# A change to a kernel

A Trainium2 kernel in raw Bass. Each change is traced through the code before it is run; then its result is given, and at the end why.

## The inputs

The reference program's inputs, by name, type and shape:

~~~text
x: float32 [8, 128, 512]
itok_B_6_15: int32 [8]
itok_B_0_15: int32 [8]
itok_B_9_3973: int32 [8]
itok_B_1_7: int32 [8]
L0_cond_base_weight: float32 [512, 512]
L0_cond_base_bias: float32 [512]
L0_cond_lora_A_w: float32 [32, 16, 512]
L0_cond_lora_B_w: float32 [32, 512, 16]
L1_cond_weight: float32 [16, 512, 512]
L2_cond_conv_w: float32 [1, 1, 5]
L3_cond_weight: float32 [512, 512]
L3_cond_bias: float32 [512]
L3_cond_lora_a_weights: float32 [8, 16, 512]
L3_cond_lora_b_weights: float32 [8, 512, 16]
L3_cond_scaling_factors: float32 [8]
~~~

## The kernel

This version passes the check below. Parts that the changes do not touch are left out, as marked.

~~~python
from contextlib import ExitStack
import concourse.bass as bass
from concourse import mybir
from concourse.alu_op_type import AluOpType as ALU
ACT = mybir.ActivationFunctionType
F32 = mybir.dt.float32
F32R = mybir.dt.float32r
I32 = mybir.dt.int32
P = 128
B, S, D = 8, 128, 512
C = D // P
R = 16
TAPS = 5
HALO = (TAPS - 1) // 2
G = 32
LOW = 3 * G
GROUP = 4
WARM_UPS = 7
DMA = 16
def layers_kernel(nc, xT, len_dram, id0, id1, id3, w0T, bias0, ab0, w1T, conv_w, w3T, bias3, ab3, out):
    ctx = ExitStack()
    with ctx:
        def sb(name, shape, dt=F32):
            return ctx.enter_context(nc.sbuf_tensor(name, shape, dt))
        def sem(name):
            return ctx.enter_context(nc.semaphore(name))
        def sems(name, n):
            return [sem(f"{name}_{k}") for k in range(n)]
        x_raw = [sb(f"x_raw_{g}", [P, GROUP, C, S]) for g in range(2)]
        x_hi = [sb(f"x_hi_{g}", [P, C, D], F32R) for g in range(2)]
        x_lo = [sb(f"x_lo_{g}", [P, C, D], F32R) for g in range(2)]
        w0_raw, w0_hi, w0_lo = sb("w0_raw", [P, C, D]), sb("w0_hi", [P, C, D], F32R), sb("w0_lo", [P, C, D], F32R)
# ... lines 33 to 43 left out
        def rows_in(home, k):
            names = "c n" if len(home.shape) == 3 else "b c n"
            return home.ap().rearrange(f"p {names} -> p ({names})")[:, k * AB0:(k + 1) * AB0]
# ... lines 47 to 60 left out
        row_sum, gate, gate_plus_1 = sb("row_sum", [P, B]), sb("gate", [P, B]), sb("gate_plus_1", [P, B])
        zero = sb("zero", [P, 1])
        bank = [ctx.enter_context(nc.psum_tensor(f"bank_{k}", [P, D], F32)) for k in range(8)]
        ps_l0 = [[bank[0], bank[1], bank[2], bank[3]], [bank[4], bank[5], bank[7], bank[0]]]
        ps_low = bank[6]
        ps_l1, ps_l3 = [bank[1], bank[2]], [bank[3], bank[7]]
        ps_x2T, ps_conv = bank[4], bank[5]
        x_first_loaded, x_second_loaded, x_rest_loaded = sems("x_first_loaded", 2), sem("x_second_loaded"), sem("x_rest_loaded")
        x_pair_loaded, w0_first_loaded = sems("x_pair_loaded", 2), sem("w0_first_loaded")
        w0_loaded, w3_loaded = sems("w0_loaded", C), sems("w3_loaded", C)
        w1_loaded = [sems(f"w1_half_{k}_loaded", 4) for k in range(2)]
        ab0_loaded, ab3_loaded = sems("ab0_loaded", B), sems("ab3_loaded", 2)
        ids_loaded, bias0_loaded, bias3_loaded = sem("ids_loaded"), sem("bias0_loaded"), sem("bias3_loaded")
        taps_and_lengths_loaded = sem("taps_and_lengths_loaded")
        stored = sems("stored", 2)
        zero_ready, warm_up_ready = sem("zero_ready"), sem("warm_up_ready")
        identity_zeroed, identity_ready, position_ready = sem("identity_zeroed"), sem("identity_ready"), sem("position_ready")
        length_ready, inv_length_ready, band_step = sem("length_ready"), sem("inv_length_ready"), sem("band_step")
        x_first_hi_ready, x_first_lo_ready = sem("x_first_hi_ready"), sem("x_first_lo_ready")
        w0_first_hi_ready, w0_first_lo_ready = sem("w0_first_hi_ready"), sem("w0_first_lo_ready")
        x_hi_ready, x_lo_ready = sem("x_hi_ready"), sem("x_lo_ready")
        w0_plus_i, w0_hi_ready, w0_lo_ready = sem("w0_plus_i"), sem("w0_hi_ready"), sem("w0_lo_ready")
        w3_plus_i, w3_hi_ready, w3_lo_ready = sem("w3_plus_i"), sem("w3_hi_ready"), sem("w3_lo_ready")
# ... lines 84 to 87 left out
        low0_done, h0_hi_ready, h0_lo_ready, l0_done = sem("low0_done"), sem("h0_hi_ready"), sem("h0_lo_ready"), sem("l0_done")
        low3_done, h3_hi_ready, h3_lo_ready, l3_done = sem("low3_done"), sem("h3_hi_ready"), sem("h3_lo_ready"), sem("l3_done")
        x1T_hi_ready, x1T_lo_ready = sem("x1T_hi_ready"), sem("x1T_lo_ready")
        l1_done, x2_ready = sem("l1_done"), sem("x2_ready")
        x2T_done, x2T_hi_ready, x2T_lo_ready = sem("x2T_done"), sem("x2T_hi_ready"), sem("x2T_lo_ready")
        row_sum_ready, conv_done, gate_ready, gate_plus_ready = sem("row_sum_ready"), sem("conv_done"), sem("gate_ready"), sem("gate_plus_ready")
        x4_ready = sem("x4_ready")
        A_COLS, B_COLS = slice(0, C * R), slice(C * R, C * R + D)
        HALVES = [slice(k * D // 2, (k + 1) * D // 2) for k in range(2)]
        PAIRS = [slice(2 * k, 2 * k + 2) for k in range(2)]
        def tokens(j):
            return slice(j * S, (j + 1) * S)
        def half_of(w, half):
            return w[:, 2 * half:2 * half + 2, :]
        def diagonals(w, half):
            flat = w[:, :, :].rearrange("p c n -> p (c n)")
            first, column = ((0, 0), (768, 512))[half]
            return flat[:, first:first + 1280].rearrange("p (k n) -> p k n", k=2)[:, :, column:column + P]
        def store(eng, b, cols):
            eng.dma_start(out[b, :, cols], x4[b % 2][:, cols]).then_inc(stored[b % 2], DMA)
        def x_chunk(g, c):
            return x_raw[g][:, :, c, :]
        def by_batch(x, c):
            return x[:, c, :].rearrange("p (b s) -> p b s", b=GROUP)
        block = ctx.enter_context(nc.Block())
        @block.sync
        def _(sp):
            def load_chunk(w_raw, w_dram, c, loaded):
                sp.dma_start(w_raw[:, c, :], w_dram[:, c * D:(c + 1) * D]).then_inc(loaded[c], DMA)
            def load_x_chunks(first, end, batches, loaded):
                sp.dma_start(x_raw[0][:, batches, first:end, :].rearrange("p b c s -> p b (c s)"),
                             xT[batches, :, first * S:end * S].rearrange("b p n -> p b n")).then_inc(loaded, DMA)
            def load_ab0(b):
                which = sp.value_load(ids[0:1, 0, b:b + 1], min_val=0, max_val=ab0.shape[0] - 1)
                if b == 4:
                    sp.wait_ge(x_lo_ready, C)
                if b == 5:
                    sp.wait_ge(w0_lo_ready, C)
                sp.dma_start(ab0_raw[b], ab0[bass.ds(which, 1), :, :].rearrange("b p n -> (b p) n")).then_inc(ab0_loaded[b], DMA)
            def load_ab3(b):
# ... lines 128 to 132 left out
            def load_w1(b):
                which = sp.value_load(ids[0:1, 1, b:b + 1], min_val=0, max_val=w1T.shape[0] - 1)
                if b == 1:
                    sp.wait_ge(x_lo_ready, 2 * C)
                if b == 2:
                    sp.wait_ge(a0_lo_ready, 5)
                    sp.wait_ge(b0_lo_ready, 5)
                if b == 3:
                    sp.wait_ge(a0_lo_ready, B)
                    sp.wait_ge(b0_lo_ready, B)
                for half in range(2):
                    if b >= 4:
                        sp.wait_ge(w1_lo_ready, 2 * (b - 4) + half + 1)
                    sp.dma_start(half_of(w1_raw[b % 4], half),
                                 w1T[bass.ds(which, 1), :, half * 2 * D:(half + 1) * 2 * D].rearrange("b p (c n) -> (b p) c n", c=2)).then_inc(w1_loaded[half][b % 4], DMA)
            sp.dma_start(w0_raw[:, 0, HALVES[1]], w0T[:, HALVES[1]]).then_inc(w0_first_loaded, DMA)
            load_x_chunks(0, 1, PAIRS[0], x_first_loaded[0])
            load_x_chunks(0, 1, PAIRS[1], x_first_loaded[1])
            sp.dma_start(w0_raw[:, 0, HALVES[0]], w0T[:, HALVES[0]]).then_inc(w0_loaded[0], DMA)
            load_chunk(w0_raw, w0T, 1, w0_loaded)
            load_x_chunks(1, 2, slice(0, GROUP), x_second_loaded)
            load_chunk(w0_raw, w0T, 2, w0_loaded)
            load_x_chunks(2, C, slice(0, GROUP), x_rest_loaded)
            load_chunk(w0_raw, w0T, 3, w0_loaded)
            for k in range(2):
                sp.dma_start(x_raw[1][:, 2 * k:2 * k + 2, :, :].rearrange("p b c s -> p b (c s)"),
                             xT[GROUP + 2 * k:GROUP + 2 * k + 2, :, :].rearrange("b p n -> p b n")).then_inc(x_pair_loaded[k], DMA)
            sp.wait_ge(ids_loaded, 3 * DMA)
            for b in range(GROUP):
# ... lines 162 to 188 left out
        def _(pool):
            def add_identity(w_raw, c, loaded, done):
                diagonal = w_raw[:, c, c * P:(c + 1) * P]
                pool.wait_ge(loaded, DMA)
                nc.gpsimd.tensor_tensor(diagonal, diagonal, identity, ALU.add).then_inc(done, 1)
            def split_a3(b):
                a_in = ab3_raw[:, b % 2, A_COLS].rearrange("p (c r) -> p c r", c=C)
                a_hi, a_lo = a3_cat[:, b % 2, :, :, 0, :], a3_cat[:, b % 2, :, :, 1, :]
                pool.wait_ge(ab3_loaded[b % 2], DMA * (b // 2 + 1))
                if b > 0:
                    pool.wait_ge(a3_lo_ready, b)
                nc.gpsimd.tensor_tensor(a_scaled[:, :, :], a_in, ab3_raw[:, b % 2, C * R + D:].unsqueeze(2).broadcast_to([P, C, R]),
                                        ALU.mult).then_inc(a3_scaled, 1)
                pool.wait_ge(a3_scaled, b + 1)
                a_in = a_scaled[:, :, :].unsqueeze(2).broadcast_to([P, C, 2, R])
                if b >= 2:
                    pool.wait_ge(l3_done, b - 1)
                nc.gpsimd.tensor_tensor(a_hi, a_in, zero[:, :].unsqueeze(2).unsqueeze(3).broadcast_to([P, C, 2, R]), ALU.add).then_inc(a3_hi_ready, 1)
                pool.wait_ge(a3_hi_ready, b + 1)
                nc.gpsimd.tensor_tensor(a_lo, a_in, a_hi.bitcast(F32), ALU.subtract).then_inc(a3_lo_ready, 1)
            def lower_b3(b):
                b_lo = b3_cat[0:G, b % 2, :]
                pool.wait_ge(b3_hi_ready, b + 1)
                nc.gpsimd.tensor_tensor(b_lo, ab3_raw[0:G, b % 2, B_COLS], b_lo.bitcast(F32), ALU.subtract).then_inc(b3_lo_ready, 1)
            def add_identity_w1(b):
                for half in range(2):
                    d = diagonals(w1_raw[b % 4], half)
                    pool.wait_ge(w1_loaded[half][b % 4], DMA * (b // 4 + 1))
                    nc.gpsimd.tensor_tensor(d, d, identity.unsqueeze(1).broadcast_to([P, 2, P]), ALU.add).then_inc(w1_plus_i, 1)
            nc.gpsimd.memset(identity_halo[:, :], 0.0).then_inc(identity_zeroed, 1)
            pool.wait_ge(identity_zeroed, 1)
            nc.gpsimd.affine_select(out=identity_halo[:, :], in_=identity_halo[:, :], compare_op=ALU.not_equal, fill=1.0,
                                    base=HALO, pattern=[[-1, P + 2 * HALO]], channel_multiplier=1).then_inc(identity_ready, 1)
            pool.wait_ge(zero_ready, 1)
            pool.wait_ge(identity_ready, 1)
            for c in range(C):
                add_identity(w0_raw, c, w0_loaded[c], w0_plus_i)
            pool.dma_start(conv_taps[:, :], conv_w.partition_broadcast(P)).then_inc(taps_and_lengths_loaded, DMA)
            pool.dma_start(length_int[:, :], len_dram.partition_broadcast(P)).then_inc(taps_and_lengths_loaded, DMA)
            pool.dma_start(bias0_cols[:, :], bias0.rearrange("o (c p) -> p (o c)", p=P), allow_slow_non_contiguous=True).then_inc(bias0_loaded, DMA)
            nc.gpsimd.iota(position[:, :], pattern=[[1, D]], base=0, channel_multiplier=0,
                           allow_small_or_imprecise_dtypes=True).then_inc(position_ready, 1)
            for b in range(2):
                add_identity_w1(b)
            for c in range(C):
                add_identity(w3_raw, c, w3_loaded[c], w3_plus_i)
            split_a3(0)
            add_identity_w1(2)
            lower_b3(0)
            for b in range(B - 1):
                if b + 3 < B:
                    add_identity_w1(b + 3)
                split_a3(b + 1)
                lower_b3(b + 1)
        @block.scalar
        def _(act):
            def raise_x(g, c):
                if g == 0 and c == 1:
                    act.wait_ge(x_second_loaded, DMA)
                if g == 0 and c == 2:
                    act.wait_ge(x_rest_loaded, DMA)
                if g == 1 and c == 0:
                    for k in range(2):
                        act.wait_ge(x_pair_loaded[k], DMA)
                nc.scalar.copy(by_batch(x_hi[g], c), x_chunk(g, c)).then_inc(x_hi_ready, 1)
            def raise_w0(c):
                act.wait_ge(w0_plus_i, c + 1)
                nc.scalar.copy(w0_hi[:, c, :], w0_raw[:, c, :]).then_inc(w0_hi_ready, 1)
            def raise_w0_first():
                act.wait_ge(w0_first_loaded, DMA)
                nc.scalar.copy(w0_hi[:, 0, HALVES[1]], w0_raw[:, 0, HALVES[1]]).then_inc(w0_first_hi_ready, 1)
                act.wait_ge(w0_plus_i, 1)
                nc.scalar.copy(w0_hi[:, 0, HALVES[0]], w0_raw[:, 0, HALVES[0]]).then_inc(w0_hi_ready, 1)
            def raise_w3(c):
                act.wait_ge(w3_plus_i, c + 1)
                nc.scalar.copy(w3_hi[:, c, :], w3_raw[:, c, :]).then_inc(w3_hi_ready, 1)
            def raise_w1(b, half):
                act.wait_ge(w1_plus_i, 2 * b + half + 1)
                if b == 1:
                    act.wait_ge(low0_done, 1)
                if b in (2, 3):
                    act.wait_ge(low0_done, 2)
                if b >= 4:
                    act.wait_ge(l1_done, b - 3)
                nc.scalar.copy(half_of(w1_hi[b % 4], half), half_of(w1_raw[b % 4], half)).then_inc(w1_hi_ready, 1)
            def raise_a0(b):
                act.wait_ge(ab0_loaded[b], DMA)
                nc.scalar.copy(a0_cat[:, b, :, :, 0, :], ab0_raw[b][:, A_COLS].rearrange("p (c r) -> p c r", c=C).unsqueeze(2).broadcast_to([P, C, 2, R])).then_inc(a0_hi_ready, 1)
            def raise_b0(b):
                nc.scalar.copy(b0_cat[:, b, :], ab0_raw[b][0:LOW, B_COLS]).then_inc(b0_hi_ready, 1)
            def raise_b3(b):
                act.wait_ge(ab3_loaded[b % 2], DMA * (b // 2 + 1))
                if b >= 2:
                    act.wait_ge(l3_done, b - 1)
                nc.scalar.copy(b3_cat[:, b % 2, :], ab3_raw[0:LOW, b % 2, B_COLS]).then_inc(b3_hi_ready, 1)
            def raise_h0(g):
                act.wait_ge(low0_done, g + 1)
                if g == 1:
                    act.wait_ge(l0_done, C)
                nc.scalar.copy(h0_cat[0:2 * G, :], ps_low[0:2 * G, :]).then_inc(h0_hi_ready, 1)
            def raise_h3(b):
                act.wait_ge(low3_done, b + 1)
                if b > 0:
                    act.wait_ge(l3_done, b)
                nc.scalar.copy(h3_cat[0:2 * G, :], ps_low[0:2 * G, 0:S]).then_inc(h3_hi_ready, 1)
            def raise_x1T(g, oc):
                act.wait_ge(l0_done, C * g + oc + 1)
                if g == 0 and oc == 0:
                    act.wait_ge(bias0_loaded, DMA)
                nc.scalar.activation(x1T_hi[g][:, oc, :], ps_l0[g][oc][:, :], ACT.Identity,
                                     bias=bias0_cols[:, oc:oc + 1]).then_inc(x1T_hi_ready, 1)
            def copy_x2(b):
                act.wait_ge(l1_done, b + 1)
                if b < 2:
                    act.wait_ge(w3_lo_ready, C)
                else:
                    act.wait_ge(x2T_done, b - 1)
                    act.wait_ge(row_sum_ready, b - 1)
                nc.scalar.copy(x2[b % 2], ps_l1[b % 2][:, :]).then_inc(x2_ready, 1)
            def raise_x2T(b):
                act.wait_ge(x2T_done, b + 1)
                if b >= 2:
                    act.wait_ge(l3_done, b - 1)
                nc.scalar.copy(x2T_hi[:, b % 2, :], ps_x2T[:, :]).then_inc(x2T_hi_ready, 1)
            def gate_rows(b):
                act.wait_ge(conv_done, b + 1)
                if b == 0:
                    act.wait_ge(inv_length_ready, 1)
                nc.scalar.activation(gate[:, b:b + 1], ps_conv[:, b:b + 1], ACT.Sigmoid, scale=inv_length[:, b:b + 1]).then_inc(gate_ready, 1)
            act.wait_ge(zero_ready, 1)
            nc.scalar.activation(gate[:, 0:1], zero[:, :], ACT.Sigmoid)
            for n, which in enumerate((id0, id1, id3)):
                act.dma_start(ids[:, n, :], which[:, :]).then_inc(ids_loaded, DMA)
            raise_w0_first()
            for c in range(1, C):
                raise_w0(c)
                raise_x(0, c)
            for c in range(C):
                raise_x(1, c)
            for b in range(GROUP):
                raise_a0(b)
            for b in range(GROUP):
                raise_b0(b)
            for b in range(GROUP, B):
                raise_a0(b)
                raise_b0(b)
            raise_h0(0)
            for oc in range(C):
                raise_x1T(0, oc)
            for b in range(2):
                for half in range(2):
                    raise_w1(b, half)
            for c in range(C):
                raise_w3(c)
            raise_h0(1)
            raise_x1T(1, 0)
            copy_x2(0)
            for oc in range(1, C):
                raise_x1T(1, oc)
            raise_b3(0)
            for b in range(B):
                raise_x2T(b)
                if b + 2 < B:
                    raise_w1(b + 2, 0)
                gate_rows(b)
                if b + 1 < B:
                    copy_x2(b + 1)
                raise_h3(b)
                if b + 2 < B:
                    raise_w1(b + 2, 1)
                if b + 1 < B:
                    raise_b3(b + 1)
            act.wait_ge(x4_ready, B)
            store(act, B - 1, HALVES[0])
        @block.vector
        def _(dve):
            def subtract(out_, full, hi):
                return nc.vector.tensor_tensor(out_, full, hi.bitcast(F32), ALU.subtract)
            def raise_x_first(k):
                dve.wait_ge(x_first_loaded[k], DMA)
                nc.vector.tensor_copy(by_batch(x_hi[0], 0)[:, PAIRS[k], :], x_chunk(0, 0)[:, PAIRS[k], :]).then_inc(x_first_hi_ready, 1)
            def lower_x_first(k):
                dve.wait_ge(x_first_hi_ready, k + 1)
                subtract(by_batch(x_lo[0], 0)[:, PAIRS[k], :], x_chunk(0, 0)[:, PAIRS[k], :],
                         by_batch(x_hi[0], 0)[:, PAIRS[k], :]).then_inc((x_first_lo_ready, x_lo_ready)[k], 1)
            def lower_w0_first(cols, hi_ready, lo_ready):
                dve.wait_ge(hi_ready, 1)
                subtract(w0_lo[:, 0, cols], w0_raw[:, 0, cols], w0_hi[:, 0, cols]).then_inc(lo_ready, 1)
            def lower_x(g, c):
                dve.wait_ge(x_hi_ready, C * g + c)
                subtract(by_batch(x_lo[g], c), x_chunk(g, c), by_batch(x_hi[g], c)).then_inc(x_lo_ready, 1)
            def lower_a0(b):
                a_in = ab0_raw[b][:, A_COLS].rearrange("p (c r) -> p c r", c=C).unsqueeze(2).broadcast_to([P, C, 2, R])
                dve.wait_ge(a0_hi_ready, b + 1)
                subtract(a0_cat[:, b, :, :, 1, :], a_in, a0_cat[:, b, :, :, 0, :]).then_inc(a0_lo_ready, 1)
            def lower_b0(b):
                dve.wait_ge(b0_hi_ready, b + 1)
                subtract(b0_cat[0:G, b, :], ab0_raw[b][0:G, B_COLS], b0_cat[0:G, b, :]).then_inc(b0_lo_ready, 1)
            def lower_w0(c):
                dve.wait_ge(w0_hi_ready, c + 1)
                subtract(w0_lo[:, c, :], w0_raw[:, c, :], w0_hi[:, c, :]).then_inc(w0_lo_ready, 1)
            def lower_w3(c):
                dve.wait_ge(w3_hi_ready, c + 1)
                subtract(w3_lo[:, c, :], w3_raw[:, c, :], w3_hi[:, c, :]).then_inc(w3_lo_ready, 1)
            def lower_w1(b, half):
                dve.wait_ge(w1_hi_ready, 2 * b + half + 1)
                subtract(half_of(w1_lo[b % 4], half), half_of(w1_raw[b % 4], half), half_of(w1_hi[b % 4], half)).then_inc(w1_lo_ready, 1)
            def lower_h0(g):
                dve.wait_ge(h0_hi_ready, g + 1)
                subtract(h0_cat[2 * G:LOW, :], ps_low[G:2 * G, :], h0_cat[G:2 * G, :]).then_inc(h0_lo_ready, 1)
            def lower_h3(b):
                dve.wait_ge(h3_hi_ready, b + 1)
                subtract(h3_cat[2 * G:LOW, :], ps_low[G:2 * G, 0:S], h3_cat[G:2 * G, :]).then_inc(h3_lo_ready, 1)
            def lower_x1T(g, oc):
                dve.wait_ge(x1T_hi_ready, C * g + oc + 1)
                nc.vector.scalar_tensor_tensor(out=x1T_lo[g][:, oc, :], in0=ps_l0[g][oc][:, :], scalar=bias0_cols[:, oc:oc + 1],
                                               in1=x1T_hi[g][:, oc, :].bitcast(F32), op0=ALU.add, op1=ALU.subtract).then_inc(x1T_lo_ready, 1)
            def lower_x2T(b):
                dve.wait_ge(x2T_hi_ready, b + 1)
                subtract(x2T_lo[:, b % 2, :], ps_x2T[:, :], x2T_hi[:, b % 2, :]).then_inc(x2T_lo_ready, 1)
            def sum_x2(b):
                dve.wait_ge(x2_ready, b + 1)
                if b == 0:
                    dve.wait_ge(position_ready, 1)
                    dve.wait_ge(length_ready, 1)
                else:
                    dve.wait_ge(row_sum_ready, b)
                nc.vector.scalar_tensor_tensor(out=masked[:, :], in0=position[:, :], scalar=length[:, b:b + 1], in1=x2[b % 2],
                                               op0=ALU.is_lt, op1=ALU.mult, accum_out=row_sum[:, b:b + 1]).then_inc(row_sum_ready, 1)
            def open_gate(b):
                dve.wait_ge(gate_ready, b + 1)
                nc.vector.tensor_scalar(gate_plus_1[:, b:b + 1], gate[:, b:b + 1], 1.0, None, ALU.add).then_inc(gate_plus_ready, 1)
            def result(b, cols):
                dve.wait_ge(gate_plus_ready, b + 1)
                dve.wait_ge(l3_done, b + 1)
                if b == 0:
                    dve.wait_ge(bias3_loaded, DMA)
                    dve.wait_ge(w3_lo_ready, C)
                if b >= 2:
                    dve.wait_ge(stored[b % 2], DMA * (b // 2))
                nc.vector.scalar_tensor_tensor(out=x4[b % 2][:, cols], in0=ps_l3[b % 2][:, cols], scalar=gate_plus_1[:, b:b + 1], in1=bias3_rows[:, cols],
                                               op0=ALU.mult, op1=ALU.add).then_inc(x4_ready, 1)
            def make_band():
                for t in range(TAPS):
                    ones_at = identity_halo[:, t:t + P]
                    if t == 0:
                        nc.vector.tensor_scalar(band[:, :], ones_at, conv_taps[:, 0:1], None, ALU.mult).then_inc(band_step, 1)
                    else:
                        dve.wait_ge(band_step, t)
                        nc.vector.scalar_tensor_tensor(out=band[:, :], in0=ones_at, scalar=conv_taps[:, t:t + 1], in1=band[:, :],
                                                       op0=ALU.mult, op1=ALU.add).then_inc(band_step, 1)
            nc.vector.memset(zero[:, :], 0.0).then_inc(zero_ready, 1)
            nc.vector.memset(h0_cat[:, 0:P].bitcast(F32), 0.0).then_inc(warm_up_ready, 1)
            raise_x_first(0)
            lower_x_first(0)
            raise_x_first(1)
            lower_w0_first(HALVES[1], w0_first_hi_ready, w0_first_lo_ready)
            lower_x_first(1)
            lower_w0_first(HALVES[0], w0_hi_ready, w0_lo_ready)
            for c in range(1, C):
                lower_x(0, c)
                lower_w0(c)
            for c in range(C):
                lower_x(1, c)
            for b in range(GROUP):
# ... lines 454 to 457 left out
            lower_b0(GROUP)
            for b in range(GROUP + 1, B):
                lower_a0(b)
            dve.wait_ge(taps_and_lengths_loaded, 2 * DMA)
            nc.vector.tensor_copy(length[:, :], length_int[:, :]).then_inc(length_ready, 1)
            dve.wait_ge(identity_ready, 1)
            make_band()
            dve.wait_ge(length_ready, 1)
            nc.vector.reciprocal(inv_length[:, :], length[:, :]).then_inc(inv_length_ready, 1)
            lower_h0(0)
            for b in range(GROUP + 1, B):
                lower_b0(b)
            for oc in range(C):
                lower_x1T(0, oc)
            for b in range(2):
                for half in range(2):
                    lower_w1(b, half)
            lower_w3(0)
            lower_h0(1)
            for c in range(1, C):
                lower_w3(c)
            for oc in range(2):
                lower_x1T(1, oc)
            sum_x2(0)
            for oc in range(2, C):
                lower_x1T(1, oc)
            for b in range(B):
                if 0 < b < B - 1:
                    result(b - 1, slice(0, D))
                lower_x2T(b)
                if b == B - 1:
                    result(b - 1, slice(0, D))
                if b + 2 < B:
                    lower_w1(b + 2, 0)
                open_gate(b)
                if b + 1 < B:
                    sum_x2(b + 1)
                lower_h3(b)
                if b + 2 < B:
                    lower_w1(b + 2, 1)
            for cols in HALVES:
                result(B - 1, cols)
        @block.tensor
        def _(pe):
            def layer0_first_chunk():
                for k in range(2):
                    rows = slice(2 * k * S, (2 * k + 2) * S)
                    pe.wait_ge(x_first_hi_ready, k + 1)
                    if k == 0:
                        pe.wait_ge(w0_first_hi_ready, 1)
                    for oc in (2, 3):
                        nc.tensor.matmul(ps_l0[0][oc][:, rows], w0_hi[:, 0, oc * P:(oc + 1) * P], x_hi[0][:, 0, rows], start=(k == 0), stop=False)
                    pe.wait_ge((x_first_lo_ready, x_lo_ready)[k], 1)
                    for oc in (2, 3):
                        nc.tensor.matmul(ps_l0[0][oc][:, rows], w0_hi[:, 0, oc * P:(oc + 1) * P], x_lo[0][:, 0, rows], start=False, stop=False)
                    if k == 0:
                        pe.wait_ge(w0_first_lo_ready, 1)
                    for oc in (2, 3):
                        nc.tensor.matmul(ps_l0[0][oc][:, rows], w0_lo[:, 0, oc * P:(oc + 1) * P], x_hi[0][:, 0, rows], start=False, stop=False)
                pe.wait_ge(w0_hi_ready, 1)
                for oc in (1, 0):
                    nc.tensor.matmul(ps_l0[0][oc][:, :], w0_hi[:, 0, oc * P:(oc + 1) * P], x_hi[0][:, 0, :], start=True, stop=False)
                    nc.tensor.matmul(ps_l0[0][oc][:, :], w0_hi[:, 0, oc * P:(oc + 1) * P], x_lo[0][:, 0, :], start=False, stop=False)
                pe.wait_ge(w0_lo_ready, 1)
                for oc in (1, 0):
                    nc.tensor.matmul(ps_l0[0][oc][:, :], w0_lo[:, 0, oc * P:(oc + 1) * P], x_hi[0][:, 0, :], start=False, stop=False)
            def layer0_chunk(c):
                pe.wait_ge(x_hi_ready, c)
                pe.wait_ge(w0_hi_ready, c + 1)
                for oc in range(C):
                    nc.tensor.matmul(ps_l0[0][oc][:, :], w0_hi[:, c, oc * P:(oc + 1) * P], x_hi[0][:, c, :], start=False, stop=False)
                pe.wait_ge(x_lo_ready, c + 1)
                for oc in range(C):
                    nc.tensor.matmul(ps_l0[0][oc][:, :], w0_hi[:, c, oc * P:(oc + 1) * P], x_lo[0][:, c, :], start=False, stop=False)
                pe.wait_ge(w0_lo_ready, c + 1)
                for oc in range(C):
                    nc.tensor.matmul(ps_l0[0][oc][:, :], w0_lo[:, c, oc * P:(oc + 1) * P], x_hi[0][:, c, :], start=False, stop=False)
            def layer0_column(oc):
                for c in range(C):
                    if oc == 0:
                        pe.wait_ge(x_lo_ready, C + c + 1)
                    if oc == 3 and c == 0:
                        pe.wait_ge(x1T_lo_ready, 1)
                    ps, rows = ps_l0[1][oc][:, :], slice(oc * P, (oc + 1) * P)
                    nc.tensor.matmul(ps, w0_hi[:, c, rows], x_hi[1][:, c, :], start=(c == 0), stop=False)
                    nc.tensor.matmul(ps, w0_hi[:, c, rows], x_lo[1][:, c, :], start=False, stop=False)
                    nc.tensor.matmul(ps, w0_lo[:, c, rows], x_hi[1][:, c, :], start=False, stop=False)
            def low_rank0(g):
                if g == 1:
                    pe.wait_ge(h0_lo_ready, 1)
                for j in range(GROUP):
                    pe.wait_ge(a0_lo_ready, GROUP * g + j + 1)
                    for c in range(C):
                        a = a0_cat[:, GROUP * g + j, c, :, :, :].rearrange("p g k r -> p (g k r)")
                        for k, part in enumerate((x_hi[g], x_lo[g])):
                            last = nc.tensor.matmul(ps_low[0:2 * G, tokens(j)], a, part[:, c, tokens(j)],
                                                    start=(c == 0 and k == 0), stop=(c == C - 1 and k == 1))
                last.then_inc(low0_done, 1)
            def add_low_rank0(g):
                pe.wait_ge(h0_lo_ready, g + 1)
                for oc in range(C):
                    for j in range(GROUP):
# ... lines 560 to 564 left out
            def layer1(b, after_first):
# ... lines 566 to 569 left out
                if b == GROUP:
                    pe.wait_ge(x1T_lo_ready, 2 * C)
                if b >= 2:
                    pe.wait_ge(x2_ready, b - 1)
# ... lines 574 to 583 left out
            def transpose_x2(b):
                pe.wait_ge(x2_ready, b + 1)
                if b == 0:
                    pe.wait_ge(x1T_lo_ready, C + 1)
                else:
                    pe.wait_ge(x2T_lo_ready, b)
                for c in range(C):
                    last = nc.tensor.transpose(ps_x2T[:, c * P:(c + 1) * P], x2[b % 2][:, c * P:(c + 1) * P], identity)
                last.then_inc(x2T_done, 1)
            def convolve(b):
                pe.wait_ge(row_sum_ready, b + 1)
                if b == 0:
                    pe.wait_ge(band_step, TAPS)
                    pe.wait_ge(x1T_lo_ready, C + 2)
                else:
                    pe.wait_ge(gate_ready, b)
                nc.tensor.matmul(ps_conv[:, b:b + 1], band[:, :], row_sum[:, b:b + 1], start=True, stop=True).then_inc(conv_done, 1)
            def layer3(b, between):
                ps, hi, lo = ps_l3[b % 2][:, :], x2T_hi[:, b % 2, :], x2T_lo[:, b % 2, :]
                pe.wait_ge(x2T_hi_ready, b + 1)
                if b == 1:
                    pe.wait_ge(x1T_lo_ready, C + 3)
                if b >= 2:
                    pe.wait_ge(x4_ready, b - 1)
                for c in range(C):
                    if b == 0:
                        pe.wait_ge(w3_lo_ready, c + 1)
                    nc.tensor.matmul(ps, hi[:, tokens(c)], w3_hi[:, c, :], start=(c == 0), stop=False)
                    nc.tensor.matmul(ps, hi[:, tokens(c)], w3_lo[:, c, :], start=False, stop=False)
                    if c == 0:
                        convolve(b)
                    if c == 1:
                        low_rank3(b, hi, lo)
                between()
                for c in range(C):
                    nc.tensor.matmul(ps, lo[:, tokens(c)], w3_hi[:, c, :], start=False, stop=False)
                pe.wait_ge(b3_lo_ready, b + 1)
                pe.wait_ge(h3_lo_ready, b + 1)
                nc.tensor.matmul(ps, h3_cat[:, :], b3_cat[:, b % 2, :], start=False, stop=True).then_inc(l3_done, 1)
            def low_rank3(b, hi, lo):
                pe.wait_ge(a3_lo_ready, b + 1)
                pe.wait_ge(x2T_lo_ready, b + 1)
                if b == 0:
                    pe.wait_ge(h0_lo_ready, 2)
                else:
                    pe.wait_ge(h3_lo_ready, b)
                for c in range(C):
                    a = a3_cat[:, b % 2, c, :, :, :].rearrange("p g k r -> p (g k r)")
                    for k, part in enumerate((hi, lo)):
                        last = nc.tensor.matmul(ps_low[0:2 * G, 0:S], a, part[:, tokens(c)], start=(c == 0 and k == 0), stop=(c == C - 1 and k == 1))
                last.then_inc(low3_done, 1)
            pe.wait_ge(warm_up_ready, 1)
            for _ in range(WARM_UPS):
                nc.tensor.matmul(bank[6][:, :], h0_cat[:, 0:P], h0_cat[:, 0:P].unsqueeze(1).broadcast_to([LOW, C, P]), start=True, stop=True)
            layer0_first_chunk()
            for c in range(1, C):
                layer0_chunk(c)
            layer0_column(0)
            low_rank0(0)
# ... lines 643 to 655 left out
def kernel(**inputs):
# ... lines 657 to 660 left out
    def row(a):
        return a.reshape(1, -1)
    def features_first(w):
        *lead, rows, _ = w.shape
        w = w.reshape(*lead, rows, C, P)
        k = len(lead)
        return w.transpose(*range(k), k + 2, k + 1, k).reshape(*lead, P, C * rows)
    def low_rank(a, b, *scales):
        n = a.shape[0]
        b = np.tile(b.transpose(0, 2, 1), (1, LOW // R, 1))
        b = np.concatenate([b, np.zeros((n, P - LOW, D), b.dtype)], axis=1)
        return np.concatenate([features_first(a), b, *(np.tile(s.reshape(n, 1, 1), (1, P, 1)) for s in scales)], axis=2)
# ... lines 673 to 689 left out
    for name, a in laid_out.items():
        a = np.ascontiguousarray(a)
        arrays[f"{name}_dram"] = a
        args.append(nc.dram_tensor(f"{name}_dram", a.shape, mybir.dt.from_np(a.dtype), kind="ExternalInput").ap())
    out = nc.dram_tensor("out_dram", (B, S, D), F32, kind="ExternalOutput").ap()
# ... lines 695 to 698 left out
~~~

## The check

Each version is built for the chip and then run in the instruction-level simulator with its race detector on. The run must end, and the outputs must be finite and agree with the reference within bounds. A version can fail by a data race, a semaphore race, a deadlock, NaN or inf, wrong values, a read of memory that it has not written, or a refusal by the build. The simulator fills memory that was never written with NaN and refuses most reads of bytes that still belong to an earlier tile.

## Change 1, to the kernel above

~~~diff
--- before.py
+++ after.py
@@ -61,13 +61,13 @@
         row_sum, gate, gate_plus_1 = sb("row_sum", [P, B]), sb("gate", [P, B]), sb("gate_plus_1", [P, B])
         zero = sb("zero", [P, 1])
         bank = [ctx.enter_context(nc.psum_tensor(f"bank_{k}", [P, D], F32)) for k in range(8)]
-        ps_l0 = [[bank[0], bank[1], bank[2], bank[3]], [bank[4], bank[5], bank[7], bank[0]]]
+        ps_l0 = [[bank[0], bank[1], bank[2], bank[3]], [bank[4], bank[7], bank[5], bank[0]]]
         ps_low = bank[6]
         ps_l1, ps_l3 = [bank[1], bank[2]], [bank[3], bank[7]]
-        ps_x2T, ps_conv = bank[4], bank[5]
-        x_first_loaded, x_second_loaded, x_rest_loaded = sems("x_first_loaded", 2), sem("x_second_loaded"), sem("x_rest_loaded")
+        ps_x2T, ps_conv = bank[4], bank[6][:, D - B:D]
+        x_first_loaded, x_rest_loaded = sems("x_first_loaded", 2), sems("x_rest_loaded", 2)
         x_pair_loaded, w0_first_loaded = sems("x_pair_loaded", 2), sem("w0_first_loaded")
-        w0_loaded, w3_loaded = sems("w0_loaded", C), sems("w3_loaded", C)
+        w0_loaded, w3_loaded = sems("w0_loaded", C - 1), sems("w3_loaded", C)
         w1_loaded = [sems(f"w1_half_{k}_loaded", 4) for k in range(2)]
         ab0_loaded, ab3_loaded = sems("ab0_loaded", B), sems("ab3_loaded", 2)
         ids_loaded, bias0_loaded, bias3_loaded = sem("ids_loaded"), sem("bias0_loaded"), sem("bias3_loaded")
@@ -76,7 +76,7 @@
         zero_ready, warm_up_ready = sem("zero_ready"), sem("warm_up_ready")
         identity_zeroed, identity_ready, position_ready = sem("identity_zeroed"), sem("identity_ready"), sem("position_ready")
         length_ready, inv_length_ready, band_step = sem("length_ready"), sem("inv_length_ready"), sem("band_step")
-        x_first_hi_ready, x_first_lo_ready = sem("x_first_hi_ready"), sem("x_first_lo_ready")
+        x_half_hi_ready, x_half_lo_ready = sem("x_half_hi_ready"), sem("x_half_lo_ready")
         w0_first_hi_ready, w0_first_lo_ready = sem("w0_first_hi_ready"), sem("w0_first_lo_ready")
         x_hi_ready, x_lo_ready = sem("x_hi_ready"), sem("x_lo_ready")
         w0_plus_i, w0_hi_ready, w0_lo_ready = sem("w0_plus_i"), sem("w0_hi_ready"), sem("w0_lo_ready")
@@ -120,7 +120,8 @@
             def load_ab0(b):
                 which = sp.value_load(ids[0:1, 0, b:b + 1], min_val=0, max_val=ab0.shape[0] - 1)
                 if b == 4:
-                    sp.wait_ge(x_lo_ready, C)
+                    sp.wait_ge(x_half_lo_ready, 4)
+                    sp.wait_ge(x_lo_ready, 2)
                 if b == 5:
                     sp.wait_ge(w0_lo_ready, C)
                 sp.dma_start(ab0_raw[b], ab0[bass.ds(which, 1), :, :].rearrange("b p n -> (b p) n")).then_inc(ab0_loaded[b], DMA)
@@ -133,7 +134,7 @@
             def load_w1(b):
                 which = sp.value_load(ids[0:1, 1, b:b + 1], min_val=0, max_val=w1T.shape[0] - 1)
                 if b == 1:
-                    sp.wait_ge(x_lo_ready, 2 * C)
+                    sp.wait_ge(x_lo_ready, 2 + C)
                 if b == 2:
                     sp.wait_ge(a0_lo_ready, 5)
                     sp.wait_ge(b0_lo_ready, 5)
@@ -150,10 +151,9 @@
             load_x_chunks(0, 1, PAIRS[1], x_first_loaded[1])
             sp.dma_start(w0_raw[:, 0, HALVES[0]], w0T[:, HALVES[0]]).then_inc(w0_loaded[0], DMA)
             load_chunk(w0_raw, w0T, 1, w0_loaded)
-            load_x_chunks(1, 2, slice(0, GROUP), x_second_loaded)
-            load_chunk(w0_raw, w0T, 2, w0_loaded)
-            load_x_chunks(2, C, slice(0, GROUP), x_rest_loaded)
-            load_chunk(w0_raw, w0T, 3, w0_loaded)
+            for k in range(2):
+                load_x_chunks(1, C, PAIRS[k], x_rest_loaded[k])
+            sp.dma_start(half_of(w0_raw, 1), w0T[:, 2 * D:].rearrange("p (c n) -> p c n", c=2)).then_inc(w0_loaded[2], DMA)
             for k in range(2):
                 sp.dma_start(x_raw[1][:, 2 * k:2 * k + 2, :, :].rearrange("p b c s -> p b (c s)"),
                              xT[GROUP + 2 * k:GROUP + 2 * k + 2, :, :].rearrange("b p n -> p b n")).then_inc(x_pair_loaded[k], DMA)
@@ -222,7 +222,7 @@
             pool.wait_ge(zero_ready, 1)
             pool.wait_ge(identity_ready, 1)
             for c in range(C):
-                add_identity(w0_raw, c, w0_loaded[c], w0_plus_i)
+                add_identity(w0_raw, c, w0_loaded[min(c, 2)], w0_plus_i)
             pool.dma_start(conv_taps[:, :], conv_w.partition_broadcast(P)).then_inc(taps_and_lengths_loaded, DMA)
             pool.dma_start(length_int[:, :], len_dram.partition_broadcast(P)).then_inc(taps_and_lengths_loaded, DMA)
             pool.dma_start(bias0_cols[:, :], bias0.rearrange("o (c p) -> p (o c)", p=P), allow_slow_non_contiguous=True).then_inc(bias0_loaded, DMA)
@@ -242,11 +242,12 @@
                 lower_b3(b + 1)
         @block.scalar
         def _(act):
+            def raise_x_half():
+                act.wait_ge(x_rest_loaded[1], DMA)
+                nc.scalar.copy(by_batch(x_hi[0], 1)[:, PAIRS[1], :], x_chunk(0, 1)[:, PAIRS[1], :]).then_inc(x_hi_ready, 1)
             def raise_x(g, c):
-                if g == 0 and c == 1:
-                    act.wait_ge(x_second_loaded, DMA)
                 if g == 0 and c == 2:
-                    act.wait_ge(x_rest_loaded, DMA)
+                    act.wait_ge(x_rest_loaded[0], DMA)
                 if g == 1 and c == 0:
                     for k in range(2):
                         act.wait_ge(x_pair_loaded[k], DMA)
@@ -300,7 +301,7 @@
             def copy_x2(b):
                 act.wait_ge(l1_done, b + 1)
                 if b < 2:
-                    act.wait_ge(w3_lo_ready, C)
+                    act.wait_ge(w3_lo_ready, b + 1)
                 else:
                     act.wait_ge(x2T_done, b - 1)
                     act.wait_ge(row_sum_ready, b - 1)
@@ -320,42 +321,54 @@
             for n, which in enumerate((id0, id1, id3)):
                 act.dma_start(ids[:, n, :], which[:, :]).then_inc(ids_loaded, DMA)
             raise_w0_first()
-            for c in range(1, C):
+            raise_w0(1)
+            raise_x_half()
+            for c in range(2, C):
+                raise_x(0, c)
+            for c in range(2, C):
                 raise_w0(c)
-                raise_x(0, c)
             for c in range(C):
                 raise_x(1, c)
             for b in range(GROUP):
                 raise_a0(b)
             for b in range(GROUP):
                 raise_b0(b)
-            for b in range(GROUP, B):
+            raise_a0(GROUP)
+            raise_b0(GROUP)
+            for b in range(GROUP + 1, B):
                 raise_a0(b)
+            raise_h0(0)
+            for half in range(2):
+                raise_w1(0, half)
+            for b in range(GROUP + 1, B):
                 raise_b0(b)
-            raise_h0(0)
             for oc in range(C):
                 raise_x1T(0, oc)
-            for b in range(2):
-                for half in range(2):
-                    raise_w1(b, half)
+            for half in range(2):
+                raise_w1(1, half)
             for c in range(C):
                 raise_w3(c)
+            raise_b3(0)
             raise_h0(1)
-            raise_x1T(1, 0)
             copy_x2(0)
-            for oc in range(1, C):
+            for oc in range(2):
                 raise_x1T(1, oc)
-            raise_b3(0)
+            for half in range(2):
+                raise_w1(2, half)
             for b in range(B):
                 raise_x2T(b)
-                if b + 2 < B:
-                    raise_w1(b + 2, 0)
-                gate_rows(b)
+                if 0 < b and b + 2 < B:
+                    raise_w1(b + 2, 1)
                 if b + 1 < B:
                     copy_x2(b + 1)
+                if b == 0:
+                    raise_x1T(1, 2)
                 raise_h3(b)
-                if b + 2 < B:
-                    raise_w1(b + 2, 1)
+                gate_rows(b)
+                if b == 0:
+                    raise_x1T(1, 3)
+                if b + 3 < B:
+                    raise_w1(b + 3, 0)
                 if b + 1 < B:
                     raise_b3(b + 1)
             act.wait_ge(x4_ready, B)
@@ -364,13 +377,16 @@
         def _(dve):
             def subtract(out_, full, hi):
                 return nc.vector.tensor_tensor(out_, full, hi.bitcast(F32), ALU.subtract)
-            def raise_x_first(k):
-                dve.wait_ge(x_first_loaded[k], DMA)
-                nc.vector.tensor_copy(by_batch(x_hi[0], 0)[:, PAIRS[k], :], x_chunk(0, 0)[:, PAIRS[k], :]).then_inc(x_first_hi_ready, 1)
-            def lower_x_first(k):
-                dve.wait_ge(x_first_hi_ready, k + 1)
-                subtract(by_batch(x_lo[0], 0)[:, PAIRS[k], :], x_chunk(0, 0)[:, PAIRS[k], :],
-                         by_batch(x_hi[0], 0)[:, PAIRS[k], :]).then_inc((x_first_lo_ready, x_lo_ready)[k], 1)
+            def raise_x_half(c, k):
+                dve.wait_ge((x_first_loaded, x_rest_loaded)[c][k], DMA)
+                nc.vector.tensor_copy(by_batch(x_hi[0], c)[:, PAIRS[k], :], x_chunk(0, c)[:, PAIRS[k], :]).then_inc(x_half_hi_ready, 1)
+            def lower_x_half(c, k):
+                if c == 1 and k == 1:
+                    dve.wait_ge(x_hi_ready, 1)
+                else:
+                    dve.wait_ge(x_half_hi_ready, 2 * c + k + 1)
+                subtract(by_batch(x_lo[0], c)[:, PAIRS[k], :], x_chunk(0, c)[:, PAIRS[k], :],
+                         by_batch(x_hi[0], c)[:, PAIRS[k], :]).then_inc(x_half_lo_ready, 1)
             def lower_w0_first(cols, hi_ready, lo_ready):
                 dve.wait_ge(hi_ready, 1)
                 subtract(w0_lo[:, 0, cols], w0_raw[:, 0, cols], w0_hi[:, 0, cols]).then_inc(lo_ready, 1)
@@ -439,14 +455,19 @@
                                                        op0=ALU.mult, op1=ALU.add).then_inc(band_step, 1)
             nc.vector.memset(zero[:, :], 0.0).then_inc(zero_ready, 1)
             nc.vector.memset(h0_cat[:, 0:P].bitcast(F32), 0.0).then_inc(warm_up_ready, 1)
-            raise_x_first(0)
-            lower_x_first(0)
-            raise_x_first(1)
+            raise_x_half(0, 0)
+            lower_x_half(0, 0)
+            raise_x_half(0, 1)
             lower_w0_first(HALVES[1], w0_first_hi_ready, w0_first_lo_ready)
-            lower_x_first(1)
+            lower_x_half(0, 1)
             lower_w0_first(HALVES[0], w0_hi_ready, w0_lo_ready)
-            for c in range(1, C):
+            raise_x_half(1, 0)
+            lower_x_half(1, 0)
+            lower_w0(1)
+            lower_x_half(1, 1)
+            for c in range(2, C):
                 lower_x(0, c)
+            for c in range(2, C):
                 lower_w0(c)
             for c in range(C):
                 lower_x(1, c)
@@ -458,43 +479,53 @@
             lower_b0(GROUP)
             for b in range(GROUP + 1, B):
                 lower_a0(b)
+            lower_h0(0)
+            for half in range(2):
+                lower_w1(0, half)
+            for oc in range(C):
+                lower_x1T(0, oc)
+            for b in range(GROUP + 1, B):
+                lower_b0(b)
+            for half in range(2):
+                lower_w1(1, half)
+            lower_w3(0)
+            lower_h0(1)
+            lower_w3(1)
             dve.wait_ge(taps_and_lengths_loaded, 2 * DMA)
             nc.vector.tensor_copy(length[:, :], length_int[:, :]).then_inc(length_ready, 1)
             dve.wait_ge(identity_ready, 1)
             make_band()
             dve.wait_ge(length_ready, 1)
             nc.vector.reciprocal(inv_length[:, :], length[:, :]).then_inc(inv_length_ready, 1)
-            lower_h0(0)
-            for b in range(GROUP + 1, B):
-                lower_b0(b)
-            for oc in range(C):
-                lower_x1T(0, oc)
-            for b in range(2):
-                for half in range(2):
-                    lower_w1(b, half)
-            lower_w3(0)
-            lower_h0(1)
-            for c in range(1, C):
-                lower_w3(c)
-            for oc in range(2):
-                lower_x1T(1, oc)
+            lower_x1T(1, 0)
             sum_x2(0)
-            for oc in range(2, C):
-                lower_x1T(1, oc)
-            for b in range(B):
-                if 0 < b < B - 1:
+            lower_w3(2)
+            lower_x2T(0)
+            lower_w3(3)
+            lower_w1(2, 0)
+            lower_h3(0)
+            open_gate(0)
+            lower_w1(2, 1)
+            lower_x1T(1, 1)
+            sum_x2(1)
+            for b in range(1, B):
+                if 1 < b < B - 1:
                     result(b - 1, slice(0, D))
                 lower_x2T(b)
-                if b == B - 1:
+                if b == 1 or b == B - 1:
                     result(b - 1, slice(0, D))
                 if b + 2 < B:
                     lower_w1(b + 2, 0)
-                open_gate(b)
-                if b + 1 < B:
+                if b > 1 and b + 1 < B:
                     sum_x2(b + 1)
                 lower_h3(b)
+                open_gate(b)
                 if b + 2 < B:
                     lower_w1(b + 2, 1)
+                if b == 1:
+                    sum_x2(2)
+                    for oc in range(2, C):
+                        lower_x1T(1, oc)
             for cols in HALVES:
                 result(B - 1, cols)
         @block.tensor
@@ -502,12 +533,12 @@
             def layer0_first_chunk():
                 for k in range(2):
                     rows = slice(2 * k * S, (2 * k + 2) * S)
-                    pe.wait_ge(x_first_hi_ready, k + 1)
+                    pe.wait_ge(x_half_hi_ready, k + 1)
                     if k == 0:
                         pe.wait_ge(w0_first_hi_ready, 1)
                     for oc in (2, 3):
                         nc.tensor.matmul(ps_l0[0][oc][:, rows], w0_hi[:, 0, oc * P:(oc + 1) * P], x_hi[0][:, 0, rows], start=(k == 0), stop=False)
-                    pe.wait_ge((x_first_lo_ready, x_lo_ready)[k], 1)
+                    pe.wait_ge(x_half_lo_ready, k + 1)
                     for oc in (2, 3):
                         nc.tensor.matmul(ps_l0[0][oc][:, rows], w0_hi[:, 0, oc * P:(oc + 1) * P], x_lo[0][:, 0, rows], start=False, stop=False)
                     if k == 0:
@@ -521,12 +552,25 @@
                 pe.wait_ge(w0_lo_ready, 1)
                 for oc in (1, 0):
                     nc.tensor.matmul(ps_l0[0][oc][:, :], w0_lo[:, 0, oc * P:(oc + 1) * P], x_hi[0][:, 0, :], start=False, stop=False)
+            def layer0_second_chunk():
+                pe.wait_ge(w0_hi_ready, 2)
+                for k in range(2):
+                    rows = slice(2 * k * S, (2 * k + 2) * S)
+                    pe.wait_ge((x_half_hi_ready, x_hi_ready)[k], (3, 1)[k])
+                    for oc in range(C):
+                        nc.tensor.matmul(ps_l0[0][oc][:, rows], w0_hi[:, 1, oc * P:(oc + 1) * P], x_hi[0][:, 1, rows], start=False, stop=False)
+                    pe.wait_ge(x_half_lo_ready, 3 + k)
+                    for oc in range(C):
+                        nc.tensor.matmul(ps_l0[0][oc][:, rows], w0_hi[:, 1, oc * P:(oc + 1) * P], x_lo[0][:, 1, rows], start=False, stop=False)
+                    pe.wait_ge(w0_lo_ready, 2)
+                    for oc in range(C):
+                        nc.tensor.matmul(ps_l0[0][oc][:, rows], w0_lo[:, 1, oc * P:(oc + 1) * P], x_hi[0][:, 1, rows], start=False, stop=False)
             def layer0_chunk(c):
                 pe.wait_ge(x_hi_ready, c)
                 pe.wait_ge(w0_hi_ready, c + 1)
                 for oc in range(C):
                     nc.tensor.matmul(ps_l0[0][oc][:, :], w0_hi[:, c, oc * P:(oc + 1) * P], x_hi[0][:, c, :], start=False, stop=False)
-                pe.wait_ge(x_lo_ready, c + 1)
+                pe.wait_ge(x_lo_ready, c - 1)
                 for oc in range(C):
                     nc.tensor.matmul(ps_l0[0][oc][:, :], w0_hi[:, c, oc * P:(oc + 1) * P], x_lo[0][:, c, :], start=False, stop=False)
                 pe.wait_ge(w0_lo_ready, c + 1)
@@ -535,7 +579,7 @@
             def layer0_column(oc):
                 for c in range(C):
                     if oc == 0:
-                        pe.wait_ge(x_lo_ready, C + c + 1)
+                        pe.wait_ge(x_lo_ready, 2 + c + 1)
                     if oc == 3 and c == 0:
                         pe.wait_ge(x1T_lo_ready, 1)
                     ps, rows = ps_l0[1][oc][:, :], slice(oc * P, (oc + 1) * P)
@@ -594,15 +638,16 @@
                 pe.wait_ge(row_sum_ready, b + 1)
                 if b == 0:
                     pe.wait_ge(band_step, TAPS)
-                    pe.wait_ge(x1T_lo_ready, C + 2)
+                    pe.wait_ge(h0_lo_ready, 2)
                 else:
                     pe.wait_ge(gate_ready, b)
+                    pe.wait_ge(h3_lo_ready, b)
                 nc.tensor.matmul(ps_conv[:, b:b + 1], band[:, :], row_sum[:, b:b + 1], start=True, stop=True).then_inc(conv_done, 1)
             def layer3(b, between):
                 ps, hi, lo = ps_l3[b % 2][:, :], x2T_hi[:, b % 2, :], x2T_lo[:, b % 2, :]
                 pe.wait_ge(x2T_hi_ready, b + 1)
                 if b == 1:
-                    pe.wait_ge(x1T_lo_ready, C + 3)
+                    pe.wait_ge(x1T_lo_ready, C + 2)
                 if b >= 2:
                     pe.wait_ge(x4_ready, b - 1)
                 for c in range(C):
@@ -610,9 +655,8 @@
                         pe.wait_ge(w3_lo_ready, c + 1)
                     nc.tensor.matmul(ps, hi[:, tokens(c)], w3_hi[:, c, :], start=(c == 0), stop=False)
                     nc.tensor.matmul(ps, hi[:, tokens(c)], w3_lo[:, c, :], start=False, stop=False)
-                    if c == 0:
+                    if c == 1:
                         convolve(b)
-                    if c == 1:
                         low_rank3(b, hi, lo)
                 between()
                 for c in range(C):
@@ -636,7 +680,8 @@
             for _ in range(WARM_UPS):
                 nc.tensor.matmul(bank[6][:, :], h0_cat[:, 0:P], h0_cat[:, 0:P].unsqueeze(1).broadcast_to([LOW, C, P]), start=True, stop=True)
             layer0_first_chunk()
-            for c in range(1, C):
+            layer0_second_chunk()
+            for c in range(2, C):
                 layer0_chunk(c)
             layer0_column(0)
             low_rank0(0)
~~~

### Trace

**Step 1. The diff, hunk by hunk.**
- PSUM: `ps_l0[1]` becomes banks 4, 7, 5, 0. `ps_conv` becomes columns 504:512 of bank 6, the bank of `ps_low`. `x_second_loaded` goes, `x_rest_loaded` becomes two semaphores, and `w0_loaded` shrinks to three.
- `x_first_*_ready` become `x_half_*_ready`.
- SP: new thresholds in `load_ab0(4)` and `load_w1(1)`. Chunks 1..3 of x arrive in two batch pairs, and w0 chunks 2 and 3 in one DMA.
- Pool: `w0_loaded[min(c, 2)]`.
- ACT: `raise_x_half`, `copy_x2` waits `w3_lo_ready` b+1, and there is a new order throughout.
- DVE: `raise_x_half`, `lower_x_half`, new order, and the first main-loop trip is unrolled.
- PE: `layer0_second_chunk`, `x_lo_ready` thresholds, waits in `convolve`, C+2 in `layer3(1)`, and `convolve` moved to c == 1.

**Step 2. Loads.** `load_x_chunks(1, C, PAIRS[k], ...)` writes `x_raw[0][:, 2k:2k+2, 1:4, :]` from columns 128:512, 384 elements on each side. `half_of(w0_raw, 1)` is [128, 2, 512], and the source is 1024 columns split by c=2. Indices 0, 1 and 2 of `w0_loaded` are used, each with one DMA of 16. Pool waits index 2 for c=2 and c=3, and both chunks are in that transfer. The shapes and names hold.

**Step 3. Are the x chunks of group 0 ready when read?** DVE raises (0,0), (0,1), (1,0), so `x_half_hi_ready` goes 1, 2, 3. `lower_x_half` waits `2 * c + k + 1` = 1, 2, 3, and for (1,1) `x_hi_ready` 1. The first increment of `x_hi_ready` is ACT's `raise_x_half`, after `x_rest_loaded[1]`. ACT then waits `x_rest_loaded[0]` at c=2, so it holds both pairs. `x_hi_ready` is 2 and 3 for chunks 2 and 3, and 4..7 for group 1. `lower_x` waits 2, 3, 4..7, which match.

`x_half_lo_ready` ends at 4. `x_lo_ready` goes 1, 2 for group 0 and 3..6 for group 1. PE waits c-1 = 1, 2, then 3..6 in `layer0_column(0)`. SP waits 4 and 2 before the fifth `ab0` load, and 6 = 2 + C before `load_w1(1)`. All agree.

**Step 4. PE second chunk.** `w0_hi_ready` 2 is `raise_w0(1)`, since `raise_w0_first` gives the first. For k=0 it waits `x_half_hi_ready` 3, lo 3 and `w0_lo_ready` 2. For k=1 it waits `x_hi_ready` 1 and lo 4. All matmuls use `start=False`. Have the bits been set? Banks 0 and 1 started at full width in the first chunk. Banks 2 and 3 started on rows 0:256, and their rows 256:512 were overwritten under clear bits. By the Trainium skill's PSUM page, a matmul without the flag adds where the bit is set. The sums are right.

**Step 5. Bank swap.** Columns 1 and 2 of group 1 go to banks 7 and 5, which have no earlier user. Bank 7 is next written by `layer3(1)`, which waits `x1T_lo_ready` C+2 = 6, the increment of `lower_x1T(1, 1)`. That is the reader of bank 7. Bank 4 keeps C+1. Bank 5 is not reused, so the late `lower_x1T(1, 2)` holds up no later use of the bank.

**Step 6. Convolution in bank 6: PE against readers.** `convolve(0)` waits `h0_lo_ready` 2, so both h0 reads are over. `convolve(b)` waits `gate_ready` b and `h3_lo_ready` b. For b=1 that is after `gate_rows(0)` and `lower_h3(0)`, hence after `raise_h3(0)`. The middle trip b=4 has the same form with 4 and 4, and the last one 7 and 7.

Could `gate_rows(b)` read while `low_rank3(b)` writes? ACT now runs `raise_h3(b)` first, and it waits `low3_done` b+1. That closes it.

Does `start=True` destroy a sum? The convolution and the low-rank group follow each other on PE, with no group open in bank 6. `start=True` clears bits, not data, and columns 0:128 and 504:512 are disjoint.

**Step 7. Bank 6: ACT against DVE.** After `raise_h3(b)`, ACT reads `ps_conv[:, b:b + 1]`, while DVE's `lower_h3(b)` waits only `h3_hi_ready` b+1 and reads partitions 32:64, columns 0:128. Nothing orders these two reads. The Trainium skill's PSUM page warns that two engines reading one bank and quadrant together collide. Both are reads of disjoint bytes, with no writer. Whether the detector counts that pair is not decided by the printed code. It stays the main risk.

**Step 8. ACT order against DVE and PE.** `w1_hi_ready` counts (0,0), (0,1), (1,0), (1,1), (2,0), (2,1), (3,0) at b=0, then (3,1) and (4,0) at b=1. At b=4, (6,1) then (7,0) follow, and (7,1) at b=5. DVE lowers in the same order. `x1T_hi_ready` is also in sequence. The w1 raises for b of 4 and more wait `l1_done` b-3.

**Step 9. Deadlock over the first trips.** `copy_x2(0)` needs `w3_lo_ready` 1 and `l1_done` 1. DVE reaches `lower_x1T(1, 0)` after ACT's copy, then `sum_x2(0)`. `lower_w3(2)`, `lower_x2T(0)` and `lower_w3(3)` have their inputs. `layer3(0)` needs w3 up to 4, band steps, row sum 1 and `x2T_lo_ready` 1, all without `lower_h3(0)`. ACT's `copy_x2(1)` needs `l1_done` 2. The older order also had it before `raise_h3(0)`, and its inputs `w1_lo_ready` 4 are present.

DVE b=1: `result(0)` needs `l3_done` 1, and `h3_lo_ready` 1 is already given. `sum_x2(2)` needs `copy_x2(2)`, which waits `x2T_done` 1 and `row_sum_ready` 1. `lower_x1T(1, 3)` gives 8 before `layer1(4)` waits for it. No printed cycle appears. The PE tail and SP's later loads are left out.

**Step 10. Pool against ACT's earlier raise.** `raise_w1(5, 0)` runs at ACT's b=2. Pool reaches `add_identity_w1(5)` after `lower_b3(2)`, which needs `raise_b3(2)` from ACT's b=1. At b=4, w1(7) needs `raise_b3(4)`, done at b=3. No cycle.

**Step 11. Reuse of memory.** `copy_x2(b)` now waits `w3_lo_ready` b+1, which suits `x2[b]` over w3 chunk b. The definition is left out, as are the homes of `masked` and `b3_cat`. The first w1 raise now follows `raise_h0(0)`, so `low0_done` 1 holds. `result(0)` still waits `w3_lo_ready` C.

**Step 12. Weighing.** Every changed count agrees with its increments, and the bank reuse is closed by the matching x1T counts. The riskiest new access is the convolution's write into bank 6, closed by `pe.wait_ge(h3_lo_ready, b)` together with `gate_ready` b. What remains is the unordered read pair of Step 7, a possible bank conflict, and the unseen aliases. A pass is the likelier forecast, with a data race the alternative.

Verdict before the run: it passes the check (chance of passing: 64 in 100).

### Result

The version failed with a data race.

~~~text
PsumBankConflict: PSUM bank conflict (core 0): DVE READ(bank_6) and the earlier Activation READ(bank_6) both use PSUM bank 6, partitions 32-63, and nothing orders them: the earlier instruction is Activation instruction #57 and engine DVE is only synchronized with Activation instructions through #56.
Prior Instruction I-740 : ACT Activation wait:S[inv_length_ready]>=1 out=[dt.float32@gate_set:[[8, 128], [1, 1]]] in=[dt.float32@bank_6_set+504:[[512, 128], [1, 1]], 0, dt.float32@inv_length_set:[[8, 128], [1, 1]], 0] func=ActivationFunctionType.Sigmoid  update:S[gate_ready]++1
Current Instruction I-999 : DVE TensorTensor wait:S[h3_hi_ready]>=1 out=[dt.float32r@h3_cat_set+8192:[[128, 32], [1, 128]]] in=[dt.float32@bank_6_set+16384:[[512, 32], [1, 128]], dt.float32@h3_cat_set+4096:[[128, 32], [1, 128]]] op=AluOpType.subtract  update:S[h3_lo_ready]++1
~~~

## Trying a fix

Step 7 found this: I-740 is `gate_rows(0)`, Activation #57, and I-999 is `lower_h3(0)`, whose `h3_hi_ready` wait covers Activation only through #56. Making `gate_rows(b)` wait `h3_lo_ready` b+1 orders every pair, because `raise_h3(b)` already precedes it on ACT.

~~~diff
--- before.py
+++ after.py
@@ -314,4 +314,5 @@
             def gate_rows(b):
                 act.wait_ge(conv_done, b + 1)
+                act.wait_ge(h3_lo_ready, b + 1)
                 if b == 0:
                     act.wait_ge(inv_length_ready, 1)
~~~

The sigmoid's read of bank 6 now follows the DVE read in every trip. The added wait closes no printed cycle: `lower_h3(b)` precedes `open_gate(b)` on DVE, its input comes from `raise_h3(b)`, and `convolve(b)` waits only the previous gate. The PE writes keep their waits. What remains is a second fault behind the first, most likely in left-out aliases, whose users were reordered. A pass is likelier. Chance of passing: 82 in 100.

The patched version passed the check.

The run confirms that the added wait cures the conflict in the simulator; the patched version was not run on a chip. "orders every pair" holds, but against the next `lower_h3` the order comes from the later `raise_h3(b + 1)`, not from `raise_h3(b)`. "`convolve(b)` waits only the previous gate" is false: it also waits `row_sum_ready` and, from b=1 on, `h3_lo_ready`, and `convolve(0)` waits no gate. A wait for `gate_ready` b+1 in `lower_h3(b)`, which was not run, could serve instead.

## Why change 1 failed

The deciding rule is in the Trainium skill's PSUM page: two engines on one bank and quadrant collide, read against read and disjoint columns included. Before the change `ps_conv` had `bank[5]`, so the gate read and DVE's read of `ps_low` never shared a bank. A chip would be harmed whenever the reads overlap: that page reports `PSUM_COLLISION` and mostly wrong data for colliding reads.

The trace in hindsight. Step 7 found the exact pair and said "Nothing orders these two reads", then left it open because "Both are reads of disjoint bytes, with no writer." That discounted the rule it had just cited. The printed `raise_h3(b)` followed by `gate_rows(b)`, against DVE's wait on `h3_hi_ready`, was enough to forecast the data race.

Step 6 treated ACT's new order as what "closes it". It does close the clash with `low_rank3(b)`, but the same order lets DVE's read start beside the gate's. Step 12 then weighed a certain lack of order as mere doubt about the detector.

Step 9's list of what `layer3(0)` needs, "all without `lower_h3(0)`", is incomplete: its last matmul also waits `h3_lo_ready` 1. This makes no printed cycle, since DVE runs `lower_h3(0)` before `result(0)`. The patched version keeps that order, and its new wait on ACT is met before `open_gate(b)` needs the gate.

To carry over. When a change moves a PSUM result into a bank that other engines use, list every pair of accesses by two different engines among ACT, DVE and PE to that bank and quadrant, reads against reads and disjoint columns included, and name the semaphore waits that order each pair.
